# Filler matmuls added to the TensorE instruction stream, with a new evenly spread step kind in the schedule string

A Trainium2 kernel in raw Bass, reviewed for correctness before it was run.

## The reference

~~~python
import numpy as np
import jax
import jax.numpy as jnp
def _softmax(x, axis=-1):
    return jax.nn.softmax(x, axis=axis)
def _gelu(x):
    return jax.nn.gelu(x, approximate=True)
def _silu(x):
    return jax.nn.silu(x)
def _sigmoid(x):
    return jax.nn.sigmoid(x)
def _layernorm(x, axis=-1, eps=1e-5):
    m = jnp.mean(x, axis=axis, keepdims=True)
    v = jnp.var(x, axis=axis, keepdims=True)
    return (x - m) / jnp.sqrt(v + eps)
def _scatter_add(tgt, idx, src, axis=0):
    return tgt.at[idx].add(src)
def _segment_sum(src, seg, n):
    return jax.ops.segment_sum(src, seg, n)
kernel_name = 'mk_adj_preln_d2_adj_64_d6db37'
def setup_inputs(seed: int = 0):
    np.random.seed(seed)
    _w = jnp.asarray
    def _rec_inputs():
        import jax
        import jax.numpy as jnp
        _gk = jax.random.key(seed)
        x = -0.0005207 + 1.001 * jax.random.normal(jax.random.fold_in(_gk, 1), (16, 1024, 64), jnp.float32)
        _w = (1.0 + jnp.arange(1024, dtype=jnp.float32)) ** -0.5
        _w = _w / _w.mean()
        _pij = jnp.clip(0.00390625 * _w[:, None] * _w[None, :], 0.0, 1.0)
        _a = jax.random.uniform(jax.random.fold_in(_gk, 2), (16, 1024, 1024)) < _pij
        _a = jnp.logical_or(_a, jnp.eye(1024, dtype=bool))
        _af = _a.astype(jnp.float32)
        _af = _af * jax.random.uniform(jax.random.fold_in(_gk, 3), (16, 1024, 1024), jnp.float32, 0.05, 1)
        adj = _af
        _nm = jnp.ones((16, 1024), dtype=bool)
        nodemask = _nm
        return x, adj, nodemask
    x, adj, nodemask = _rec_inputs()
    def _L0_gnn_setup():
        import jax, jax.numpy as jnp
        import numpy as np
        key = jax.random.key(seed)
        k1, k2 = jax.random.split(key)
        B, N, D = (8, 4096, 64)
        x = jax.random.normal(k1, (B, N, D), dtype=jnp.float32)
        A = jax.random.uniform(k2, (B, N, N), dtype=jnp.float32)
        return {'x': x, 'A': A}
    _L0_gnn_all = _L0_gnn_setup()
    _L0_gnn_in = {k: v for k, v in _L0_gnn_all.items() if k in ()}
    del _L0_gnn_all
    def _L1_gnn_setup():
        import jax, jax.numpy as jnp
        import numpy as np
        B, N, C, H = (8, 512, 64, 128)
        T, K = (10, 2)
        TAUS = (0.25, 0.5, 0.75)
        WTS = (0.25, 0.5, 0.25)
        EPS_GIN = 0.0
        AVG_DEG = 32.0
        key = jax.random.key(seed)
        ks = jax.random.split(key, 6)
        x = jax.random.normal(ks[0], (B, N, C), jnp.float32)
        u = jax.random.uniform(ks[1], (B, N, N))
        a = u < AVG_DEG / N
        adj = jnp.maximum(a, jnp.swapaxes(a, 1, 2)).astype(jnp.float32)
        mask = jax.random.bernoulli(ks[2], 0.9, (B, N))
        W1 = jax.random.normal(ks[3], (C, H), jnp.float32) / np.float32(np.sqrt(C))
        b1 = jnp.zeros((H,), jnp.float32)
        W2 = jax.random.normal(ks[4], (H, C), jnp.float32) / np.float32(np.sqrt(H))
        b2 = jnp.zeros((C,), jnp.float32)
        return {'x': x, 'adj': adj, 'mask': mask, 'W1': W1, 'b1': b1, 'W2': W2, 'b2': b2}
    _L1_gnn_all = _L1_gnn_setup()
    _L1_gnn_in = {k: v for k, v in _L1_gnn_all.items() if k in ('W1', 'b1', 'W2', 'b2', )}
    del _L1_gnn_all
    return {
        "x": x,
        "adj": adj,
        "nodemask": nodemask,
        "L1_gnn_W1": _L1_gnn_in["W1"],
        "L1_gnn_b1": _L1_gnn_in["b1"],
        "L1_gnn_W2": _L1_gnn_in["W2"],
        "L1_gnn_b2": _L1_gnn_in["b2"],
    }
def reference(x, adj, nodemask, L1_gnn_W1, L1_gnn_b1, L1_gnn_W2, L1_gnn_b2):
    import jax
    import jax.numpy as jnp
    def _L0_gnn_ref(x, A):
        import jax, jax.numpy as jnp
        import numpy as np
        deg = jnp.clip(jnp.sum(A, axis=2, keepdims=True), 1.0, None)
        A_norm = A / deg
        messages = jnp.matmul(A_norm, x)
        return messages
    def _L1_gnn_ref(x, adj, mask, W1, b1, W2, b2):
        import jax, jax.numpy as jnp
        import numpy as np
        B, N, C, H = (8, 512, 64, 128)
        T, K = (10, 2)
        TAUS = (0.25, 0.5, 0.75)
        WTS = (0.25, 0.5, 0.25)
        EPS_GIN = 0.0
        AVG_DEG = 32.0
        Bc, Nc, Cc = x.shape
        eye = jnp.eye(Nc, dtype=bool)
        adj_ = jnp.where(eye, 1.0, adj)
        neigh = (adj_ > 0) & ~eye
        ni = neigh.astype(jnp.int32)
        rank = jnp.cumsum(ni, axis=-1) - ni
        nb = ni.sum(-1)
        skip = jnp.where(nb > T, (nb + K - 1) // K, 1)
        skip = jnp.maximum(skip, 1)
        sk = skip[:, :, None]
        rem = neigh & (sk > 1) & (rank % sk == sk - 1) & mask[:, :, None]
        rem = rem | jnp.swapaxes(rem, 1, 2)
        adj_d = jnp.where(rem, 0.0, adj_)
        nd = adj_d > 0
        vals = jnp.where(nd[..., None], x[:, None, :, :], jnp.inf)
        s = jnp.sort(vals, axis=2)
        nv = nd.sum(2)
        agg = jnp.zeros_like(x)
        for tau, w in zip(TAUS, WTS):
            pos = jnp.asarray(tau, x.dtype) * jnp.maximum(nv - 1, 0).astype(x.dtype)
            lo = jnp.floor(pos).astype(jnp.int32)
            hi = jnp.ceil(pos).astype(jnp.int32)
            frac = (pos - lo.astype(x.dtype))[..., None]
            idx_lo = jnp.broadcast_to(lo[:, :, None, None], (Bc, Nc, 1, Cc))
            idx_hi = jnp.broadcast_to(hi[:, :, None, None], (Bc, Nc, 1, Cc))
            v_lo = jnp.take_along_axis(s, idx_lo, axis=2)[:, :, 0, :]
            v_hi = jnp.take_along_axis(s, idx_hi, axis=2)[:, :, 0, :]
            agg = agg + jnp.asarray(w, x.dtype) * (v_lo + frac * (v_hi - v_lo))
        agg = jnp.where(nv[..., None] > 0, agg, 0.0)
        out = (1.0 + EPS_GIN) * x + agg
        h = jax.nn.relu(out @ W1 + b1)
        y = h @ W2 + b2
        return y * mask[..., None].astype(y.dtype)
    h = jnp.maximum(_layernorm(x, axis=-1), 0.0)
    x = x + _L0_gnn_ref(h, adj)
    h = jnp.maximum(_layernorm(x, axis=-1), 0.0)
    x = x + _L1_gnn_ref(h, adj, nodemask, L1_gnn_W1, L1_gnn_b1, L1_gnn_W2, L1_gnn_b2)
    return x
_drawn_inputs = setup_inputs
def setup_inputs(seed=0):
    import zlib
    import numpy as np
    out = dict(_drawn_inputs(seed))
    spreads = {'L1_gnn_b1': (0.0, 0.1), 'L1_gnn_b2': (0.0, 0.1)}
    factors = {}
    for name, (base, spread) in spreads.items():
        noise = np.random.default_rng([zlib.crc32(name.encode()), seed]).standard_normal(out[name].shape)
        drawn = base * np.exp(spread * noise) if base else spread * noise
        out[name] = jnp.asarray(drawn.astype(out[name].dtype))
    for name, factor in factors.items():
        out[name] = (out[name] * factor).astype(out[name].dtype)
    return out
~~~

## The kernel before

This version passed the check below.

Parts that the change does not touch are left out, as marked.

~~~python
import itertools
from collections import Counter
from contextlib import ExitStack
import concourse.bass as bass
from concourse import mybir
ALU = mybir.AluOpType
ACT = mybir.ActivationFunctionType
F32 = mybir.dt.float32
F16 = mybir.dt.float16
I32 = mybir.dt.int32
AX = mybir.AxisListType.X
B, N, C, H = 16, 1024, 64, 128
P = 128
T = N // P
NP = B // 2
TAUS = (0.25, 0.5, 0.75)
WTS = (0.25, 0.5, 0.25)
HSCALE = 4096.0
BIG = 1.0e9
NOMATCH = 9999.0
COLS = 512
RING = 3
TB = 3
ORDER = (
    "XnMnnUAMMMDWDDUDDAMAMAWRDDADMAUAMDADDUDDRANUUMANDDWNADDgUUUUDUAMMMkDSSSSDSSDMMUSDSDRAUMUWAUhADAMRDDl"
    "DDADDUUDNDiDHTbDDgADNUBNXkSMnnMMDDUSUWUSUDSShMSnAAAbHASUDMMUSrDTMRBUUDMcMDDDDfiALDWDrlDFUfRMDADDAADN"
    "DAUcFLcLFcMLLFFgFLkcNNAdMFFSSFWdSSSmccVRUUdmLLMAmeddemmmLcDdLFSddFdFmmSmUdUedAAKDmKSelUedDhMctDMDRWA"
    "MKDKDDmFNDVdKmDNTADcDDDFXUHmdFeDNDLndieKdmLgKDbDmcdecmLLLddFmFBkFdSSSSSGmSScSGFnmdndKtFFmeUmMMcLUeAc"
    "dcAvFHvAfbUMtrKWUmoDMDpDdDFTRimMteMAADBUMDFrtmdDApdDUUmQAMWtDpehmQWtQFDeARLDADQcFDUtFMUQALtMcLlKDDDQ"
    "tDpFDcNQtMFQUFNJNcftLpghtkMQULcLFFFQUtAcLpDUdmdSQJtDSmdmFSSRQdAtDDttAQLMSmetDddSSFabJlVMtmcmtUetAMJU"
    "etdQdtASLtttdmtDRFcMDDDmVQUeQJNdmmAecQQWATDLtDdNdQDKQQNcFUKDQXmDDDpAFWdFDpDQcHigmQFcQQmEFdkenLGEmSEL"
    "eddLLmFmndbEnddSSeSSUmFBFeMmSMmdctrUMFmdEALmSecDeKKcmdSKELcKMEDHDtTURADFidDEFFDMLtdDvmtBrEdMKvtoEAAD"
    "eFtMmDWUUmAMtQDDDDEcFDcKdFDcmQDKLOhUAQDRDWQpetMAFKtFFLQMcgpULQUlLJMtGFLNOQFFQtQUdkUMUSmbNQQhSScSUmdJ"
    "AQURLMJNDSAUMJdtdLtAApDDUAlXcmdpUDDtSSmttfSMfDJdDteRLDepAtMQFmtdtpDDpWtDLDDHNDgAtANmDcmtWDUtDQeNmFDF"
    "LdmLAQtednQmadQcndnUTkmeUSSFdSQtMcbSSFFdUQVKLtLtcQtpiQQMSMMKQUVRSQmBSAdcQFmQHDEedcAFKcdMAUADFUmmderT"
    "dKAKmMEtWmeDddDMDKBcLdmEieDEmDDFFAFKemLDDDDFDdmKEtcADtddcFmvrDDRvUMFeELEogdmmeEdDDthmmcFEKAlNLMFtkpt"
    "NEEpLcFMNMtFQGUUcWQAQSSDheUDLtlSDSLLMASSSQtSpDFQKFRQQUccMUHALJQtFQtUDdFFMdMMtQttmLApGmJQtDmdQcFOORtX"
    "NpJdteQTAUWdtaDNdDtDQdemtdmcDmDDDmNDJgQbnmQWdetefAFFdmDLtLDVUeUmFDJntDQtQcdnAMtQttidkmmSKcQtdSSKtQAS"
    "ApQMFFLpLMUcBUpfdSMQcQUSFQdmmHQEeSSdeRAAmEdtmcdFrdWLmAFdDbeDMmUEmDcEAKLLTUKKKDDmFceeLFdDEMcFiEEmDMtd"
    "tLFEDDULMKcDBRvtDdmvmrEtdFoAFMtcDmeFcQEdtEmDQADQdFmKetUUlhFWMtMeDDFcFDFKQcDVtQMOFGNAGFQAgJFtpddkQcmQ"
    "JQmMSaSLMNSSKRmhLtdNQtLdcQtmQcJtdLeFtSdetDpFSSAmttUUUJFlSDdATdcDLMDJmmDtdLtceUemdRMQpFAtmDeQmQtFNADF"
    "LQmdHtiDDQtKdDLUXtKQDDcNmLUtQLdtNQpDWbpOmnDtUAdpFnQQUUQnKpfBAQAUFmDpDDDMQQEgMFtdMkSWSeAmLdemLEESKHSc"
    "DmDMSUdSeKmLcSebLSEdcUdLdrDAKcDDEDTmDeRFmAUFFMmdEEMicFBEDFtdErtWdFtmccADAKOmvLeMvDtdEFoUcdmdKtLDMDDm"
    "ARFtLeDhEFMmDAtDpDlpFDcQteNFFMKMQtQcQNQtgUFkMQFWFLcAUQLUSUUDSUDSfVKAcNDMQSMRdDJdSQSMAtJtQAtASmStQMmL"
    "VDthWFdRADcGGpQttlNamdtLdpeNFJtmDeDtmNtXDdDDDDOetUcQHDDTdpnmFAmdJmpiVtmWUdeDngJDQmdAQLtdAQeDtfFQULLd"
    "FptKtncbtKmQkSMFULQpcKSdLmMMccQQSdQQLFQFQQSSmEBFAdemKMcmeedmtUHRKfUbDdDESEmMmddEcFeSmFeAFddimLLKdMUU"
    "tSrLFFDdmcTtcDVBDDrAmvmDKAvdEEoMLUtMARFDDEEWetKGpKdtDmDAedpDEcFtOFEDcQDEFmceMQtUFhQmAMQcFtUOJFQLDDMp"
    "DDFlJQJNAtQMQLgtckFFQpSUQptcmWQdmSdKNdcQtdeLFtNmedcmtFdtdtdSpLUeLmmpGAUtFQtcSQmDDJQJdpSSRmtdDtDFAetD"
    "dtQmmdLMttaeFFQQKmQmmAttLLhStQcdtDFASVFdQUQKQLfTDQAdFULmQiHDDbQEWMfeeDldDMDmEBceEmDccDmEmKdcdddDDVtK"
    "MFEFFrRmmEeedDLDEFLENccKtNLgmNEkSdLSvtSvoEFmSpFdKmmSpdebKpEKKtQQetQdQdtiemmQtpQpJGLFtQQtKSpJtQQQJQtc"
    "cFtFQQtcFQStJcthtFtlFGptpFtFFJdtddQmctmmQetcQdmdcmtQtttdtetFmmQtdFecQmddeFmHQdmmFQQSdQeFcmdFTmdmKadQ"
    "EBcecKFdcrKmddeEcFemOeKmdddFcdKKmFFOmetcKFmdmcEtvdKvtFoQmmQtmdtppKtQVFFQQtQEdQmeLtQtQLdQtQKmteVQteEQ"
    "JtEtOEEEJGtpGJQtEppLQtEJLLtJtLQQQLttLLLtttQtttttQQaQQOQQQpppEEEEEEELEEOfEEOfLLLL"
)
ROW = N + 2 * C + 2 * C + 32
R_H1, R_X1, R_ND, R_NB, R_DST, R_MK, R_DUMP = (
    N, N + 2 * C, N + 4 * C, N + 4 * C + 2, N + 4 * C + 4, N + 4 * C + 6, N + 4 * C + 8)
FEAT = R_DUMP - R_X1
BLOCKS = {"b1": (0, 128, 384), "hub": (1, 0, 128), "b2a": (0, 512, 256), "b2b": (1, 768, 256)}
LANES1 = [384, 384, 384, 384, 360, 208, 112, 48]
LANES2 = [512, 512, 352, 160]
CHUNKS = (
    [[("b1", d, 1, LANES1[d])] for d in range(1, 5)] + [[("b1", d, 1, LANES1[d]) for d in range(5, 8)]]
    + [[("hub", d, 1, 128) for d in range(1, 5)], [("hub", d, 1, 128) for d in range(5, 9)],
       [("hub", d, 1, 128) for d in range(9, 12)] + [("hub", d, 1, 64) for d in range(12, 14)],
       [("hub", 14, 2, 64), ("hub", 32, 16, 8), ("hub", 48, 16, 4)],
       [("hub", 16, 8, 32), ("hub", 24, 8, 16), ("hub", 64, 32, 2)]]
    + [[("b2a", 1, 1, 256), ("b2a", 2, 1, 256)], [("b2a", 3, 1, 160)], [("b2b", 1, 1, 256), ("b2b", 2, 1, 96)]])
def by_slots(c):
    pieces = CHUNKS[c]
    if pieces[0][0] == "b1" or len(pieces) < 2 or any(nd > 1 for _, _, nd, _ in pieces):
        return None
    n = max(i for i in range(len(pieces)) if sum(nn for _, _, _, nn in pieces[:i]) <= 256)
    return pieces[:n], pieces[n:]
OF = {"b1": [0, 1, 2, 3, 4], "hub": [5, 6, 7, 8, 9], "b2a": [10, 11], "b2b": [12]}
GROUPS = {"b1": "b1", "hub": "hub", "b2a": "b2", "b2b": "b2"}
HUB_LANES = 184
HUB_LISTS = [(0, 56, 128), (16, 12, 32), (32, 46, 8), (48, 2, 8), (64, 54, 2), (80, 10, 2), (96, 44, 2), (112, 0, 2)]
HUB_EMPTY = [(12, 4, 120, 64), (8, 8, 28, 16), (0, 16, 6, 4), (0, 16, 44, 2), (0, 16, 0, 2)]
HUB_PARTS = [(32, 96, 16), (8, 24, 32), (2, 6, 64), (0, 2, 128)]
SPREAD = [(14, 2, 64), (16, 8, 32), (24, 8, 16), (32, 16, 8), (48, 16, 4), (64, 32, 2)]
IOTAS = {d: sum(nd * nn for _, nd, nn in SPREAD[:i]) for i, (d, _, _) in enumerate(SPREAD)}
IOTAS_N = sum(nd * nn for _, nd, nn in SPREAD)
NETS = {
    "b1": [[(0, 1), (2, 3)], [(4, 5), (6, 7)], [(0, 2), (1, 3)], [(4, 6), (5, 7)], [(1, 2), (5, 6)],
           [(0, 4), (1, 5)], [(2, 6), (3, 7)], [(2, 4), (3, 5)], [(1, 2), (3, 4)], [(5, 6)]],
    "b2": [[(0, 1)], [(2, 3)], [(0, 2)], [(1, 3)], [(1, 2)]],
}
LANES = {"b1": LANES1, "b2": LANES2}
RANK0 = {"b1": 128, "b2": 512, "hub": 0}
COEFS = {
    "b1": [[(d, LANES1[d])] for d in range(5)] + [[(d, LANES1[d]) for d in range(5, 8)]],
    "b2": [[(0, 512)], [(1, 512)], [(2, 352), (3, 160)]],
    "hub": [(0, 0, 4), (0, 4, 4), (0, 8, 4), (0, 12, 4), (1, 0, 16), (1, 16, 16), (2, 0, 64), (3, 0, 128)],
}
HUB_SLOTS = (16, 32, 64, 128)
CO_AT = [sum(HUB_PARTS[j][1] * HUB_SLOTS[j] for j in range(part)) for part in range(4)]
CO_N = sum(nn * slots for (_, nn, _), slots in zip(HUB_PARTS, HUB_SLOTS))
(CF_ID, CF_BIASQ, CF_WQ, CF_EPS, CF_UNMARK, CF_DST, CF_CAP, CF_BIASP, CF_STEP, CF_DUMP, CF_BACK, CF_SKIP, CF_HALF,
 CF_N) = (0, 128, 131, 134, 135, 136, 144, 152, 155, 172, 174, 176, 178, 179)
STEPS = (-1, 1, 2, 3, 4, 5, 6, 7, 8, 11, 12, 16, 24, 32, 48, 64, 2 * N)
CLASSES = len(STEPS) - 1
COEFS_N = 3 * P
def packed(d, b, rt):
    return 16 * (rt - 1) + 2 * d + b if rt < 4 else 48 + 8 * (rt - 4) + 2 * d + b
(CH_ID, CH_4K, CH_OFF, CH_SEL, CH_PRE, CH_REST) = range(6)
MARK_UP = 1023.5
UNMARK = MARK_UP - 1.0
def merge_stages(n):
    p = 1
    while p < n:
        k = p
        while k >= 1:
            yield p, k
            k //= 2
        p *= 2
def halvings(n):
    return [(p, k) for p, k in merge_stages(n)]
def stage_views(x, p, k):
    if k == p:
        v = x.rearrange("q (b h p) n -> q b h (p n)", h=2, p=p)
        return v[:, :, 0, :], v[:, :, 1, :], None
    c = 2 * p // k
    v = x.rearrange("q (b c k) n -> q b c (k n)", c=c, k=k)
    return v[:, :, 1:c - 1:2, :], v[:, :, 2:c:2, :], v[:, :, 0:c:c - 1, :]
HUB_STAGES = [(16, p, k) for p, k in merge_stages(16)]
# ... lines 127 to 141 left out
def strands():
# ... lines 143 to 158 left out
        for part in range(3):
            add("N", "n1", g, b, part)
        for c, kind in (("h", "hi"), ("l", "lo"), ("g", "cls"), ("k", "key")):
            add(c, kind, g, b)
        add("b", "tab", g, b)
        for k in range(T):
            add("S", "sca", g, b, k)
        for c, kind in (("H", "hub"), ("T", "thin"), ("i", "find"), ("B", "rank"), ("r", "take")):
            add(c, kind, g, b)
    def fill(g, blk):
        _, r0, width = BLOCKS[blk]
        for rt in range(r0 // P, (r0 + width) // P):
            for b in range(2):
                add("L", "ldr", g, b, rt)
                add("c", "cn", g, b, rt)
                add("F", "pos", g, b, rt)
            add("F", "turn", g, rt)
    def coefficients(g):
        for b in range(2):
            add("f", "ldf", g, b)
            add("V", "dgv", g, b)
        add("v", "nvt", g)
        add("v", "nvr", g)
        add("o", "co", g)
        for ch in range(2):
            add("G", "flg", g, ch)
        add("a", "any", g)
    def weigh(g, blk):
        n = len(COEFS[blk])
        for i in range(n):
            add("p" if blk == "hub" else "Q", "cr", g, blk, i)
            if blk != "hub":
                add("Q", "wm", g, blk, i)
        if blk == "hub":
            for part in range(len(HUB_PARTS)):
                add("Q", "wm", g, blk, part)
            add("Q", "red", g)
        add("Q", "wz", g, blk)
    def finish(g):
        add("E", "ov", g)
        for ch in range(2):
            for b in range(2):
                add("E", "f1", g, b, ch)
            add("E", "f2", g, ch)
            add("E", "yt", g, ch)
            add("E", "mk", g, ch)
        for ch in range(2):
            add("O", "out", g, ch)
    for g in range(NP):
        add("X", "lx", g)
        for part in range(3):
            add("n", "n0", g, part)
        for b in range(2):
            prepare(g, b)
        for blk in BLOCKS:
            fill(g, blk)
        coefficients(g)
        for c in range(len(CHUNKS)):
            for half in range(2):
                add("d", "gd", g, c, half)
                add("m", "gm", g, c, half)
            add("e", "gc", g, c)
        for c, blk in (("K", "b1"), ("J", "b2")):
            for i in range(len(NETS[blk])):
                add(c, "cmp", g, blk, i)
        add("t", "slf", g)
        for i in range(len(HUB_STAGES)):
            add("t", "bat", g, i)
        for blk in COEFS:
            weigh(g, blk)
        finish(g)
    return s
def plan():
    pl = Plan()
    strand = strands()
    at = dict.fromkeys(strand, 0)
    for c in ORDER:
        kind, *a = strand[c][at[c]]
        at[c] += 1
        if kind in ("cum", "pos", "turn", "key", "tab", "nvt", "nvr", "flg", "f1", "f2"):
            pl.use("T", kind, *a)
        elif kind == "gd" and a[2] == 0:
            pl.use("G", *a[:2])
        elif kind == "cr":
            pl.use("S", *a)
            pl.s_left.append((kind, *a) if a[1] == "hub" else ("wm", *a))
        elif kind == "yt" or kind == "wm" and a[1] != "hub" and a[2] == 0:
            pl.m_left.append(("mk", *a) if kind == "yt" else ("wz", *a[:2]))
        pl.do(kind, *a)
        if (kind, *a) == ("n0", 0, 0):
            pl.do("start")
    return pl
class Once:
    def __init__(self, e):
        self.e, self.had = e, {}
    def wait_ge(self, sem, value):
        if self.had.get(id(sem), 0) < value:
            self.e.wait_ge(sem, value)
            self.had[id(sem)] = value
class Tally:
    def __init__(self):
        self.n = 0
    def up(self):
        self.n += 1
        return 1
def program(nc, x_d, adjt_d, mask_d, w1_d, b1_d, w2_d, b2_d, cf_d, ch_d, ci_d, sel_d, um_d, row_d, rank_d, h1_d, out_d):
    with ExitStack() as ctx:
        def sb(name, shape, dt=F32):
            return ctx.enter_context(nc.sbuf_tensor(name, shape, dt))
        def sem(name):
            return ctx.enter_context(nc.semaphore(name))
        psT = ctx.enter_context(nc.psum_tensor("psT", [P, TB, 512], F32))
        ps = {k: ctx.enter_context(nc.psum_tensor("ps" + k, [P, 512], F32)) for k in ("L", "S", "G0", "G1", "M")}
        X = sb("X", [P, 2, T, C])
        H0A = sb("H0A", [P, 2 * T, C + 1])
        XC = sb("XC", [P, 2 * T, C])
        HL = sb("HL", [P, 2, 3, T, C], F16)
        AT = sb("AT", [P, RING, 2, COLS])
        NEIT = sb("NEIT", [P, 2 * T * COLS], F16)
        UM = sb("UM", [P, COLS], F16)
        CB = sb("CB", [P, T])
        HB = sb("HB", [P, ROW], F16)
        HSK = sb("HSK", [P, 8])
        NW = sb("NW", [P, 8], F16)
        FOUND = sb("FOUND", [P, 8], mybir.dt.uint32)
        JI = sb("JI", [P, 2], I32)
        RK = sb("RK", [P, 2], I32)
        ADR = sb("ADR", [P, 4], I32)
        BACK = sb("BACK", [P, 2])
        AT2 = sb("AT2", [P, 4])
        GONE = sb("GONE", [P, 1], F16)
        FLO = sb("FLO", [P, 2], F16)
        VR = sb("VR", [P, T, ROW], F16)
        RR = sb("RR", [P, 2, R_X1], F16)
        CO = sb("CO", [P, CO_N])
        FR = sb("FR", [P, 4, T, FEAT], F16)
        POS = [sb("POSA", [P, 2, T, 384], F16), sb("POSB", [P, 2, T, 256], F16)]
        OHB = sb("OHB", [P, 2, 2, 4 * COLS], F16)
        HUB = sb("HUB", [P, 2 * 16 * HUB_LANES])
        WA = {"b1": sb("W8", [P, 10, 384]), "b2": sb("W4", [P, 5, 512])}
        Z = sb("Z", [P, 2, N])
        COEF = sb("COEF", [P, COEFS_N], F16)
        RQ = sb("RQ", [P, 2, COEFS_N], F16)
        NV = sb("NV", [P, 2 * T])
        NVT = sb("NVT", [2 * T, P], F16)
        GE = sb("GE", [P, T, CLASSES + 1], F16)
        IN = sb("IN", [P, T, CLASSES], F16)
        AHEAD = sb("AHEAD", [P, T, CLASSES], F16)
        PLACE = sb("PLACE", [P, T, CLASSES], F16)
        SEL = sb("SEL", [2 * T, COEFS_N], F16)
        HID = sb("HID", [P, 2, 512])
        JUNK = sb("JUNK", [P, 2, N], mybir.dt.int8)
        ROWS = sb("ROWS", [1, N], F16)
        ANY = sb("ANY", [1, NP])
        ANYS = sb("ANYS", [1, 2 * NP])
        CF = sb("CF", [P, CF_N])
        CH = sb("CH", [P, 6, P], F16)
        CI = sb("CI", [P, IOTAS_N], F16)
# ... lines 317 to 320 left out
        MK = sb("MK", [P, B * T], F16)
        ST = sb("ST", [P, 6, 3 * T])
        SK = sb("SK", [P, 8, T])
        RS = sb("RS", [P, T])
        RT = sb("RT", [T, P], I32)
        IDX = sb("IDX", [P, 2, T], I32)
        FLC = sb("FLC", [P, 2, T], F16)
        FB = sb("FB", [P, 16])
        FT = sb("FT", [P, 10], F16)
        FI = sb("FI", [P, 6], I32)
        FK = sb("FK", [1, 4], I32)
        MARK = sb("MARK", [P, 1])
        idf = CF[:, CF_ID:CF_ID + P]
        idh = CH[:, CH_ID, :]
        MU8 = HID[:, 1, 0:P // 4].bitcast(mybir.dt.uint8)
        RED = HUB[:, 2 * 16 * HUB_LANES - P:2 * 16 * HUB_LANES]
# ... lines 337 to 346 left out
        CONST = 12 * 16
# ... lines 348 to 371 left out
        MADE = {(g, blk): 1 + max(nth["gd", g, c, 1] for c in OF[blk]) for g in range(NP) for blk in OF}
        LAST = {"b1": (1, "b2a"), "hub": (1, "b2b"), "b2a": (0, "b1"), "b2b": (0, "hub")}
        GATHERED = {(g, blk): 1 + max(nth["gm", g, c, 1] for c in OF[blk]) for g in range(NP) for blk in OF}
        ROWED = {g: 1 + max(nth[s] for s in steps if s[0] == "cr" and s[1] == g) for g in range(NP)}
        SUMMED = {(s[1], s[2]): 1 + i for i, s in enumerate(s for s in steps if s[0] == "wz" and s[2] != "hub")}
        WZED = {g: 1 + max(nth["wz", g, blk] for blk in RANK0) for g in range(NP)}
        FLAGS = 2 * 16
# ... lines 379 to 459 left out
        def tensor(e):
# ... lines 461 to 467 left out
            def messages(g, b, hf, kp):
# ... lines 469 to 474 left out
                for kk in range(2):
                    for t in range(4):
                        m = e.matmul(ps["L"][:, 65 * t:65 * t + 65], AT[:, n % RING, kk, t * P:t * P + P],
                                     H0A[:, T * b + 2 * kp + kk, :], start=(kp == kk == t == 0),
                                     stop=(kp == 3 and kk == 1 and t == 3), skip_group_check=True)
                m.then_inc(p_msg, 1)
            def ranks_up(g, b, t, ch):
# ... lines 482 to 484 left out
                for kk in range(4):
                    at = COLS * (4 * ch + kk) + P * (t % 4)
                    m = e.matmul(o[:, kk * P:COLS], half(t // 4)[:, at:at + P], UM[:, 0:COLS - kk * P],
                                 start=(kk == 0), stop=(kk == 3), skip_group_check=True)
                m.then_inc(t_full, 1)
            def nodes_ahead(g, b):
                w.wait_ge(o_cls, 2 * g + b + 1)
                o = t_free("key", g, b)[:, 0:T * CLASSES].rearrange("p (t c) -> p t c", c=CLASSES)
                ones = UM[:, P:2 * P]
                e.matmul(o, CH[:, CH_PRE, :], GE[:, :, 0:CLASSES], start=True, stop=False, skip_group_check=True)
                for t in range(T - 1):
                    e.matmul(o[:, t + 1:T, :], ones, GE[:, t, 0:CLASSES].unsqueeze(1).to_broadcast([P, T - 1 - t, CLASSES]),
                             start=False, stop=False, skip_group_check=True)
                for t in range(1, T):
                    e.matmul(o[:, 0:t, :], ones, GE[:, t, 1:CLASSES + 1].unsqueeze(1).to_broadcast([P, t, CLASSES]),
                             start=False, stop=False, skip_group_check=True)
                e.matmul(o, CH[:, CH_REST, :], GE[:, :, 1:CLASSES + 1], start=False, stop=True,
                         skip_group_check=True).then_inc(t_full, 1)
            def ranks_turned(g, b):
                w.wait_ge(v_rank, 2 * g + b + 1)
                e.transpose(t_free("tab", g, b)[0:T, 0:P], RS[:, :], idf).then_inc(t_full, 1)
            def positions_up(g, b, rt):
# ... lines 507 to 509 left out
                for k in range(T):
                    m = e.transpose(o[:, k * P:k * P + P], RR[:, n % 2, k * P:k * P + P], idh)
                m.then_inc(t_full, 1)
            def turn(g, rt):
                o = t_free("turn", g, rt)
                for b in range(2):
                    n = nth["ldr", g, b, rt]
                    w.wait_ge(d_row[n % 2], 16 * (n // 2 + 1))
                    h1 = RR[:, n % 2, R_H1:R_H1 + 2 * C].bitcast(F32)
                    m = e.matmul(o[C * b:C * b + C, 0:P], h1, idf, start=True, stop=True, skip_group_check=True)
                m.then_inc(t_full, 1)
            def valid_up(g):
                w.wait_ge(a_cn, 2 * T * (g + 1))
                e.transpose(t_free("nvt", g)[0:2 * T, 0:P], NV[:, :], idf).then_inc(t_full, 1)
            def valid_rows(g):
                w.wait_ge(t_empty, t_use("nvt", g) + 1)
                o = t_free("nvr", g)
                for j in range(3):
                    m = e.matmul(o[:, j * P:j * P + P], SEL[:, j * P:j * P + P], NVT[:, :], start=(j == 0),
                                 stop=(j == 2), skip_group_check=True)
                m.then_inc(t_full, 1)
            def flags(g, ch):
                w.wait_ge(o_flag, 2 * (g + 1))
                o = t_free("flg", g, ch)
                for j in range(4):
                    for b in range(2):
                        m = e.matmul(o[0:32, j * P:j * P + P], FLC[:, b, 4 * ch + j:4 * ch + j + 1].to_broadcast([P, 32]),
                                     idh, start=(j == 0 and b == 0), stop=False, skip_group_check=True)
                for b in range(2):
                    m = e.matmul(o[0:32, :], FLO[:, b:b + 1].to_broadcast([P, 32]),
                                 UM[:, P:P + 1].to_broadcast([P, COLS]), start=False, stop=(b == 1), skip_group_check=True)
                m.then_inc(t_full, 1)
            def gather(g, c, half):
                u, n = bank["G", g, c], nth["gd", g, c, half]
                bk, cols = ps[f"G{u % 2}"], sum(nd * nn for _, _, nd, nn in CHUNKS[c])
                w.wait_ge(v_oh, n + 1)
                w.wait_ge(v_lo, 2 * (g + 1))
# ... lines 547 to 549 left out
                if parts:
                    first, own = (sum(nn for _, _, _, nn in p) for p in parts)
                    at, cols = (first, own) if half else (0, first)
                    for k in range(T):
                        for part in range(2):
                            for b in range(2):
                                m = e.matmul(bk[C * b:C * b + C, at:at + cols], HL[:, part, (2 * g + b) % 3, k, :],
                                             OHB[:, n % 2, b, k * cols:k * cols + cols], start=(k == 0 and part == 0),
                                             stop=(k == T - 1 and part == 1), skip_group_check=True)
                    m.then_inc(p_gm, 1)
                    return
                for kk in range(4):
                    k = 4 * half + kk
                    for part in range(2):
                        for b in range(2):
                            m = e.matmul(bk[C * b:C * b + C, 0:cols], HL[:, part, (2 * g + b) % 3, k, :],
                                         OHB[:, n % 2, b, kk * cols:kk * cols + cols],
                                         start=(k == 0 and part == 0), stop=(k == T - 1 and part == 1),
                                         skip_group_check=True)
                m.then_inc(p_gm, 1)
            def coef_rows(g, blk, i):
                u = bank["S", g, blk, i]
                bk = ps["S"]
                w.wait_ge(o_coef, g + 1)
                if u:
                    w.wait_ge(*s_left(u - 1))
                r0 = RANK0[blk]
                if blk == "hub":
                    part, d0, nd = COEFS[blk][i]
                    r0, nn, _ = HUB_PARTS[part]
                    if part >= 2:
                        for n in range(nn):
                            for b in range(2):
                                ov = bk[C * b:C * b + C, 0:nd * nn].rearrange("p (d n) -> p d n", n=nn)
                                at = P * b + r0 + n
                                m = e.matmul(ov[:, :, n], COEF[:, at:at + 1].to_broadcast([P, C]),
                                             CH[:, CH_SEL, 0:nd], start=(n == 0), stop=(n == nn - 1),
                                             skip_group_check=True)
                        m.then_inc(p_cr, 1)
                        return
                    pieces = [(d, d, r0, P + r0, nn) for d in range(d0, d0 + nd)]
                else:
                    pieces = [(packed(d, 0, (r0 + n) // P), packed(d, 1, (r0 + n) // P), 2 * P, 2 * P, min(P, nn - n))
                              for d, nn in COEFS[blk][i] for n in range(0, nn, P)]
                at = 0
                for j, (d0, d1, c0, c1, nn) in enumerate(pieces):
                    for b, d, c in ((0, d0, c0), (1, d1, c1)):
                        m = e.matmul(bk[C * b:C * b + C, at:at + nn], CH[:, CH_SEL, d:d + 1].to_broadcast([P, C]),
                                     COEF[:, c:c + nn], start=(j == 0), stop=(j == len(pieces) - 1),
                                     skip_group_check=True)
                    at += nn
                m.then_inc(p_cr, 1)
            def add_slots(g, blk, i):
                w.wait_ge(v_wm, nth["wm", g, blk, i] + 1)
                if i == 0:
                    if m_use:
                        w.wait_ge(*m_left(m_use - 1))
                last = len(LANES[blk]) - 1
                for d, nn in COEFS[blk][i]:
                    m = e.matmul(ps["M"][:, 0:nn], idf, WA[blk][:, FINAL[blk][d], 0:nn], start=(d == 0), stop=(d == last),
                                 skip_group_check=True)
                if d == last:
                    m.then_inc(p_ws, 1)
            def first_product(g, b, ch):
                w.wait_ge(v_ov, g + 1)
                o = t_free("f1", g, b, ch)
                e.matmul(o, W1[C * b:C * b + C, :], Z[C * b:C * b + C, g % 2, 512 * ch:512 * ch + 512], start=True,
                         stop=True).then_inc(t_full, 1)
            def second_product(g, ch):
                o = t_free("f2", g, ch)
                for b in range(2):
                    w.wait_ge(t_empty, t_use("f1", g, b, ch) + 1)
                    m = e.matmul(o[C * b:C * b + C, :], W2[:, :], HID[:, b, :], start=True, stop=True,
                                 skip_group_check=True)
                m.then_inc(t_full, 1)
            def turn_back(g, ch):
                w.wait_ge(t_empty, t_use("f2", g, ch) + 1)
                if m_use:
                    w.wait_ge(*m_left(m_use - 1))
                for j in range(4):
                    at = 512 * ch + j * P
                    m = e.transpose(ps["M"][:, j * P:j * P + P], Z[:, g % 2, at:at + P], idf)
                m.then_inc(p_yt, 1)
            w.wait_ge(d_const, CONST)
            for kind, *a in steps:
                if kind == "start":
                    w.wait_ge(v_mkf, 1)
                    e.transpose(ps["M"][:, 0:P], HID[:, 0, 0:P], idf).then_inc(p_mask, 1)
                    w.wait_ge(v_mk, 1)
                elif kind == "msg":
                    messages(*a)
                elif kind == "cum":
                    ranks_up(*a)
                elif kind == "key":
                    nodes_ahead(*a)
                elif kind == "tab":
                    ranks_turned(*a)
                elif kind == "pos":
                    positions_up(*a)
                elif kind == "turn":
                    turn(*a)
                elif kind == "nvt":
                    valid_up(*a)
                elif kind == "nvr":
                    valid_rows(*a)
                elif kind == "flg":
                    flags(*a)
                elif kind == "gm":
                    gather(*a)
                elif kind == "cr":
                    coef_rows(*a)
                elif kind == "wm" and a[1] != "hub":
                    add_slots(*a)
                    m_use += a[2] == 0
                elif kind == "f1":
                    first_product(*a)
                elif kind == "f2":
                    second_product(*a)
                elif kind == "yt":
                    turn_back(*a)
                    m_use += 1
        MOVES, FINAL = {}, {}
        for blk, spares in (("b1", 3), ("b2", 2)):
            n = len(LANES[blk])
            loc, spare = {d: d - 1 for d in range(1, n)}, list(range(n - 1, n - 1 + spares))
            for i, pair in enumerate(NETS[blk]):
                moves = []
                for hi, lo in pair:
                    dst = spare.pop(0)
                    top = spare.pop(0) if hi not in loc else loc[hi]
                    moves.append((loc.get(hi), loc[lo], top, dst, LANES[blk][lo]))
                    loc[hi] = top
                for (hi, lo), (_, old, _, dst, _) in zip(pair, moves):
                    loc[lo] = dst
                    spare.append(old)
                MOVES[blk, i] = moves
            FINAL[blk] = loc
        def lists(buf, at, size, lanes):
            return buf[:, at:at + size * lanes].rearrange("p (d n) -> p d n", n=lanes)
        L16 = [lists(h, 0, 16, HUB_LANES) for h in hb]
        L32 = [lists(hb[1], 0, 32, 44), lists(hb[1], 1408, 32, 44)]
        L64 = [lists(hb[1], 1408, 64, 10), lists(hb[1], 1408 + 640, 64, 10)]
        L128 = [lists(hb[1], 1408, 128, 2), lists(hb[1], 1408 + 256, 128, 2)]
        def buffers(i):
            size, p, k = HUB_STAGES[i]
            bufs = {16: L16, 32: L32, 64: L64, 128: L128}[size]
            if size == 16:
                return bufs[i % 2], bufs[1 - i % 2]
            j = sum(1 for s_ in HUB_STAGES[:i] if s_[0] == size)
            return bufs[1 - j % 2], bufs[j % 2]
        MOVED = [sum(1 for _, p, k in HUB_STAGES[:i + 1] if k != p) for i in range(len(HUB_STAGES))]
        def normed(layer, n):
            if layer == 0:
                return XC[:, :, :], H0A[:, :, 0:C], slice(0, 2 * T)
            return XC[:, T * (n % 2):T * (n % 2) + T, :], feat(VR, R_H1, C), slice(2 * T, 3 * T)
        def scalar(e):
            w, own = Once(e), Tally()
            def deviation(layer, n, part):
                cen, sq, at = normed(layer, n)
                if part == 0:
                    w.wait_ge(cen_made[layer], n + 1)
                    e.activation(sq, cen, ACT.Square).then_inc(a_sq[layer], 1)
                elif part == 1:
                    w.wait_ge(v_var[layer], n + 1)
                    e.activation(ST[:, 3, at], ST[:, 2, at], ACT.Sqrt, bias=CF[:, CF_EPS:CF_EPS + 1],
                                 scale=1.0 / C).then_inc(a_sd[layer], 1)
            def ranked(g, b, t, ch):
                u = t_use("cum", g, b, t, ch)
                w.wait_ge(t_full, u + 1)
# ... lines 719 to 798 left out
            def out_of_g(g, c):
                u = bank["G", g, c]
                bk = ps[f"G{u % 2}"]
                w.wait_ge(p_gm, nth["gm", g, c, 1] + 1)
                blk, = [GROUPS[n] for n, cs in OF.items() if c in cs]
# ... lines 804 to 830 left out
            def hub_weights(g, i):
# ... lines 832 to 835 left out
                if g:
                    w.wait_ge(v_wm, nth["wm", g - 1, "hub", part] + 1)
                e.activation(CO[:, at:at + nd * nn], ps["S"][:, 0:nd * nn], ACT.Copy).then_inc(a_co, 1)
            def hub_self(g):
                w.wait_ge(t_empty, turned(g, "hub"))
# ... lines 841 to 918 left out
            for dst, src in (
                    (CF[:, :], cf_d), (CH[:, :, :], ch_d), (CI[:, :], ci_d), (SEL[:, :], sel_d), (UM[:, :], um_d),
                    (W1[0:C, :], w1_d), (W1[C:P, :], w1_d), (W2[:, :], w2_d),
                    (B1[:, :], b1_d.rearrange("(h o) -> h o", o=1)),
# ... lines 923 to 969 left out
        def vector(e):
# ... lines 971 to 1004 left out
            def turned_mask():
                w.wait_ge(d_const, CONST)
                e.tensor_copy(HID[:, 0, 0:P], MU8).then_inc(v_mkf, 1)
                w.wait_ge(p_mask, 1)
                e.tensor_copy(MK[:, :], ps["M"][:, 0:P]).then_inc(v_mk, 1)
            def second_norm(g, b, part):
                if part == 0:
# ... lines 1012 to 1021 left out
            def result(g, b, t0):
                lv = ps["L"][:, 0:260].rearrange("p (t c) -> p t c", c=65)
                dg = ST[:, 5, 4 * (t0 // 4):4 * (t0 // 4) + 4]
                w.wait_ge(p_msg, nth["msg", g, b, t0 // 4, 3] + 1)
# ... lines 1026 to 1111 left out
            def weigh(g, blk, i):
                if blk == "hub":
# ... lines 1114 to 1121 left out
                    return
                bk = ps["S"]
                w.wait_ge(p_cr, nth["cr", g, blk, i] + 1)
                at = 0
# ... lines 1126 to 1164 left out
            def total(g, blk):
# ... lines 1166 to 1169 left out
                else:
                    w.wait_ge(p_ws, SUMMED[g, blk])
                    src = ps["M"][:, 0:LANES[blk][0]]
                zz = Z[:, g % 2, r0:r0 + src.shape[1]]
                e.scalar_tensor_tensor(out=zz, in0=zz, scalar=1.0 / HSCALE, in1=src, op0=ALU.mult, op1=ALU.add).then_inc(
                    v_wz, 1)
            def masked(g, ch):
                mk = FR[:, 2 * (g % 2):2 * (g % 2) + 2, 4 * ch:4 * ch + 4, R_MK - R_X1:R_MK - R_X1 + 2].bitcast(F32)
                w.wait_ge(p_yt, 2 * g + ch + 1)
                e.tensor_tensor(Z[:, g % 2, 512 * ch:512 * ch + 512].rearrange("p (t b c) -> p t b c", b=2, c=C),
                                ps["M"][:, :].rearrange("p (t b c) -> p t b c", b=2, c=C),
                                mk.rearrange("p b t o -> p t b o").to_broadcast([P, 4, 2, C]), ALU.mult).then_inc(v_fa, 1)
            def overflow(g):
# ... lines 1183 to 1574 left out
def kernel(x, adj, nodemask, L1_gnn_W1, L1_gnn_b1, L1_gnn_W2, L1_gnn_b2):
    import numpy as np
    import concourse.bacc as bacc
    from concourse.bass_utils import run_bass_kernel_spmd
    nc = bacc.Bacc("TRN2", target_bir_lowering=False, num_devices=1, dynamic_dma_scratch_size=4096)
    cf, ch, ci, sel, um = constants()
    given = {
# ... lines 1582 to 1586 left out
    for name, a in given.items():
        a = np.ascontiguousarray(a)
        arrays[f"in_{name}"] = a
        args.append(nc.dram_tensor(f"in_{name}", a.shape, mybir.dt.from_np(a.dtype),
                                   kind="ExternalInput").ap())
    rows = [nc.dram_tensor(f"rows{i}", (N, ROW), F16, kind="Internal").ap() for i in range(B)]
    ranks = [nc.dram_tensor(f"ranks{i}", (N, 1), I32, kind="Internal").ap() for i in range(B)]
    h1 = nc.dram_tensor("h1", (B, N, C), F32, kind="Internal").ap()
    out = nc.dram_tensor("out_0", (B * N, C), F32, kind="ExternalOutput").ap()
# ... lines 1596 to 1599 left out
~~~

## The change

The change keeps TensorE active through stretches where it would wait for other engines, so that its clock gate stays released and the real matmuls run at the full rate. Sixteen small steps per graph pair, each of four fp16 matmuls of 252 columns, are spread at even distances through `ORDER`. They write a part of the message bank that no other code uses, columns 260 to 511 of `ps["L"]`, and nobody reads the result. They pass `start=False` so that the sums being built in columns 0 to 259 keep their written-bits.

~~~diff
--- before.py
+++ after.py
@@ -20,38 +20,41 @@
 NOMATCH = 9999.0
 COLS = 512
 RING = 3
 TB = 3
+BUSY = 16
 ORDER = (
-    "XnMnnUAMMMDWDDUDDAMAMAWRDDADMAUAMDADDUDDRANUUMANDDWNADDgUUUUDUAMMMkDSSSSDSSDMMUSDSDRAUMUWAUhADAMRDDl"
-    "DDADDUUDNDiDHTbDDgADNUBNXkSMnnMMDDUSUWUSUDSShMSnAAAbHASUDMMUSrDTMRBUUDMcMDDDDfiALDWDrlDFUfRMDADDAADN"
-    "DAUcFLcLFcMLLFFgFLkcNNAdMFFSSFWdSSSmccVRUUdmLLMAmeddemmmLcDdLFSddFdFmmSmUdUedAAKDmKSelUedDhMctDMDRWA"
-    "MKDKDDmFNDVdKmDNTADcDDDFXUHmdFeDNDLndieKdmLgKDbDmcdecmLLLddFmFBkFdSSSSSGmSScSGFnmdndKtFFmeUmMMcLUeAc"
-    "dcAvFHvAfbUMtrKWUmoDMDpDdDFTRimMteMAADBUMDFrtmdDApdDUUmQAMWtDpehmQWtQFDeARLDADQcFDUtFMUQALtMcLlKDDDQ"
-    "tDpFDcNQtMFQUFNJNcftLpghtkMQULcLFFFQUtAcLpDUdmdSQJtDSmdmFSSRQdAtDDttAQLMSmetDddSSFabJlVMtmcmtUetAMJU"
-    "etdQdtASLtttdmtDRFcMDDDmVQUeQJNdmmAecQQWATDLtDdNdQDKQQNcFUKDQXmDDDpAFWdFDpDQcHigmQFcQQmEFdkenLGEmSEL"
-    "eddLLmFmndbEnddSSeSSUmFBFeMmSMmdctrUMFmdEALmSecDeKKcmdSKELcKMEDHDtTURADFidDEFFDMLtdDvmtBrEdMKvtoEAAD"
-    "eFtMmDWUUmAMtQDDDDEcFDcKdFDcmQDKLOhUAQDRDWQpetMAFKtFFLQMcgpULQUlLJMtGFLNOQFFQtQUdkUMUSmbNQQhSScSUmdJ"
-    "AQURLMJNDSAUMJdtdLtAApDDUAlXcmdpUDDtSSmttfSMfDJdDteRLDepAtMQFmtdtpDDpWtDLDDHNDgAtANmDcmtWDUtDQeNmFDF"
-    "LdmLAQtednQmadQcndnUTkmeUSSFdSQtMcbSSFFdUQVKLtLtcQtpiQQMSMMKQUVRSQmBSAdcQFmQHDEedcAFKcdMAUADFUmmderT"
-    "dKAKmMEtWmeDddDMDKBcLdmEieDEmDDFFAFKemLDDDDFDdmKEtcADtddcFmvrDDRvUMFeELEogdmmeEdDDthmmcFEKAlNLMFtkpt"
-    "NEEpLcFMNMtFQGUUcWQAQSSDheUDLtlSDSLLMASSSQtSpDFQKFRQQUccMUHALJQtFQtUDdFFMdMMtQttmLApGmJQtDmdQcFOORtX"
-    "NpJdteQTAUWdtaDNdDtDQdemtdmcDmDDDmNDJgQbnmQWdetefAFFdmDLtLDVUeUmFDJntDQtQcdnAMtQttidkmmSKcQtdSSKtQAS"
-    "ApQMFFLpLMUcBUpfdSMQcQUSFQdmmHQEeSSdeRAAmEdtmcdFrdWLmAFdDbeDMmUEmDcEAKLLTUKKKDDmFceeLFdDEMcFiEEmDMtd"
-    "tLFEDDULMKcDBRvtDdmvmrEtdFoAFMtcDmeFcQEdtEmDQADQdFmKetUUlhFWMtMeDDFcFDFKQcDVtQMOFGNAGFQAgJFtpddkQcmQ"
-    "JQmMSaSLMNSSKRmhLtdNQtLdcQtmQcJtdLeFtSdetDpFSSAmttUUUJFlSDdATdcDLMDJmmDtdLtceUemdRMQpFAtmDeQmQtFNADF"
-    "LQmdHtiDDQtKdDLUXtKQDDcNmLUtQLdtNQpDWbpOmnDtUAdpFnQQUUQnKpfBAQAUFmDpDDDMQQEgMFtdMkSWSeAmLdemLEESKHSc"
-    "DmDMSUdSeKmLcSebLSEdcUdLdrDAKcDDEDTmDeRFmAUFFMmdEEMicFBEDFtdErtWdFtmccADAKOmvLeMvDtdEFoUcdmdKtLDMDDm"
-    "ARFtLeDhEFMmDAtDpDlpFDcQteNFFMKMQtQcQNQtgUFkMQFWFLcAUQLUSUUDSUDSfVKAcNDMQSMRdDJdSQSMAtJtQAtASmStQMmL"
-    "VDthWFdRADcGGpQttlNamdtLdpeNFJtmDeDtmNtXDdDDDDOetUcQHDDTdpnmFAmdJmpiVtmWUdeDngJDQmdAQLtdAQeDtfFQULLd"
-    "FptKtncbtKmQkSMFULQpcKSdLmMMccQQSdQQLFQFQQSSmEBFAdemKMcmeedmtUHRKfUbDdDESEmMmddEcFeSmFeAFddimLLKdMUU"
-    "tSrLFFDdmcTtcDVBDDrAmvmDKAvdEEoMLUtMARFDDEEWetKGpKdtDmDAedpDEcFtOFEDcQDEFmceMQtUFhQmAMQcFtUOJFQLDDMp"
-    "DDFlJQJNAtQMQLgtckFFQpSUQptcmWQdmSdKNdcQtdeLFtNmedcmtFdtdtdSpLUeLmmpGAUtFQtcSQmDDJQJdpSSRmtdDtDFAetD"
-    "dtQmmdLMttaeFFQQKmQmmAttLLhStQcdtDFASVFdQUQKQLfTDQAdFULmQiHDDbQEWMfeeDldDMDmEBceEmDccDmEmKdcdddDDVtK"
-    "MFEFFrRmmEeedDLDEFLENccKtNLgmNEkSdLSvtSvoEFmSpFdKmmSpdebKpEKKtQQetQdQdtiemmQtpQpJGLFtQQtKSpJtQQQJQtc"
-    "cFtFQQtcFQStJcthtFtlFGptpFtFFJdtddQmctmmQetcQdmdcmtQtttdtetFmmQtdFecQmddeFmHQdmmFQQSdQeFcmdFTmdmKadQ"
-    "EBcecKFdcrKmddeEcFemOeKmdddFcdKKmFFOmetcKFmdmcEtvdKvtFoQmmQtmdtppKtQVFFQQtQEdQmeLtQtQLdQtQKmteVQteEQ"
-    "JtEtOEEEJGtpGJQtEppLQtEJLLtJtLQQQLttLLLtttQtttttQQaQQOQQQpppEEEEEEELEEOfEEOfLLLL"
+    "XnMnnUAMMMDWDDUDDAMAMAWzRDDADMAUAMDADDUDDRANUUzMANDDWNADDgUUUUDUAMMMkDzSSSSDSSDMMUSDSDRAUMUWAzUhADAM"
+    "RDDlDDADDUUDNDiDHzTbDDgADNUBNXkSMnnMMDDUzSUWUSUDSShMSnAAAbHASUDMzMUSrDTMRBUUDMcMDDDDfiAzLDWDrlDFUfRM"
+    "DADDAADNDAUzcFLcLFcMLLFFgFLkcNNAdMzFFSSFWdSSSmccVRUUdmLLMAzmeddemmmLcDdLFSddFdFmmzSmUdUedAAKDmKSelUe"
+    "dDhMcztDMDRWAMKDKDDmFNDVdKmDzNTADcDDDFXUHmdFeDNDLndizeKdmLgKDbDmcdecmLLLddFzmFBkFdSSSSSGmSScSGFnmdnz"
+    "dKtFFmeUmMMcLUeAcdcAvFzHvAfbUMtrKWUmoDMDpDdDFTzRimMteMAADBUMDFrtmdDApzdDUUmQAMWtDpehmQWtQFDeAzRLDADQ"
+    "cFDUtFMUQALtMcLlzKDDDQtDpFDcNQtMFQUFNJNczftLpghtkMQULcLFFFQUtAczLpDUdmdSQJtDSmdmFSSRQdAztDDttAQLMSme"
+    "tDddSSFabJzlVMtmcmtUetAMJUetdQdtASzLtttdmtDRFcMDDDmVQUeQJzNdmmAecQQWATDLtDdNdQDKQzQNcFUKDQXmDDDpAFWd"
+    "FDpDzQcHigmQFcQQmEFdkenLGEmSzELeddLLmFmndbEnddSSeSSzUmFBFeMmSMmdctrUMFmdEALzmSecDeKKcmdSKELcKMEDHDzt"
+    "TURADFidDEFFDMLtdDvmtBzrEdMKvtoEAADeFtMmDWUUmzAMtQDDDDEcFDcKdFDcmQDKLzOhUAQDRDWQpetMAFKtFFLQzMcgpULQ"
+    "UlLJMtGFLNOQFFQtzQUdkUMUSmbNQQhSScSUmdJzAQURLMJNDSAUMJdtdLtAApDzDUAlXcmdpUDDtSSmttfSMfzDJdDteRLDepAt"
+    "MQFmtdtpDDzpWtDLDDHNDgAtANmDcmtWDzUtDQeNmFDFLdmLAQtednQmazdQcndnUTkmeUSSFdSQtMcbzSSFFdUQVKLtLtcQtpiQ"
+    "QMSMzMKQUVRSQmBSAdcQFmQHDEezdcAFKcdMAUADFUmmderTdKAzKmMEtWmeDddDMDKBcLdmEizeDEmDDFFAFKemLDDDDFDdmKzE"
+    "tcADtddcFmvrDDRvUMFeEzLEogdmmeEdDDthmmcFEKAlNzLMFtkptNEEpLcFMNMtFQGUzUcWQAQSSDheUDLtlSDSLLMAzSSSQtSp"
+    "DFQKFRQQUccMUHAzLJQtFQtUDdFFMdMMtQttmLAzpGmJQtDmdQcFOORtXNpJdtzeQTAUWdtaDNdDtDQdemtdmczDmDDDmNDJgQbn"
+    "mQWdetefAzFFdmDLtLDVUeUmFDJntDQtQzcdnAMtQttidkmmSKcQtdSSzKtQASApQMFFLpLMUcBUpfdSzMQcQUSFQdmmHQEeSSde"
+    "RAAzmEdtmcdFrdWLmAFdDbeDMmUzEmDcEAKLLTUKKKDDmFceeLzFdDEMcFiEEmDMtdtLFEDDULzMKcDBRvtDdmvmrEtdFoAFMztc"
+    "DmeFcQEdtEmDQADQdFmKeztUUlhFWMtMeDDFcFDFKQcDzVtQMOFGNAGFQAgJFtpddkQczmQJQmMSaSLMNSSKRmhLtdNzQtLdcQtm"
+    "QcJtdLeFtSdetDpzFSSAmttUUUJFlSDdATdcDLzMDJmmDtdLtceUemdRMQpFAtzmDeQmQtFNADFLQmdHtiDDQztKdDLUXtKQDDcN"
+    "mLUtQLdtNzQpDWbpOmnDtUAdpFnQQUUQznKpfBAQAUFmDpDDDMQQEgMFztdMkSWSeAmLdemLEESKHSczDmDMSUdSeKmLcSebLSEd"
+    "cUdzLdrDAKcDDEDTmDeRFmAUFFzMmdEEMicFBEDFtdErtWdFtmzccADAKOmvLeMvDtdEFoUcdzmdKtLDMDDmARFtLeDhEFMmDzAt"
+    "DpDlpFDcQteNFFMKMQtQzcQNQtgUFkMQFWFLcAUQLUSUzUDSUDSfVKAcNDMQSMRdDJdzSQSMAtJtQAtASmStQMmLVDtzhWFdRADc"
+    "GGpQttlNamdtLdzpeNFJtmDeDtmNtXDdDDDDOeztUcQHDDTdpnmFAmdJmpiVtzmWUdeDngJDQmdAQLtdAQeDtzfFQULLdFptKtnc"
+    "btKmQkSMzFULQpcKSdLmMMccQQSdQQLFzQFQQSSmEBFAdemKMcmeedmztUHRKfUbDdDESEmMmddEcFezSmFeAFddimLLKdMUUtSr"
+    "LFzFDdmcTtcDVBDDrAmvmDKAvdzEEoMLUtMARFDDEEWetKGpKzdtDmDAedpDEcFtOFEDcQDEFzmceMQtUFhQmAMQcFtUOJFQzLDD"
+    "MpDDFlJQJNAtQMQLgtckzFFQpSUQptcmWQdmSdKNdcQztdeLFtNmedcmtFdtdtdSpLUzeLmmpGAUtFQtcSQmDDJQJdzpSSRmtdDt"
+    "DFAetDdtQmmdLMzttaeFFQQKmQmmAttLLhStQzcdtDFASVFdQUQKQLfTDQAdFzULmQiHDDbQEWMfeeDldDMDzmEBceEmDccDmEmK"
+    "dcdddDDVztKMFEFFrRmmEeedDLDEFLEzNccKtNLgmNEkSdLSvtSvoEFzmSpFdKmmSpdebKpEKKtQQeztQdQdtiemmQtpQpJGLFtQ"
+    "QtzKSpJtQQQJQtccFtFQQtcFQzStJcthtFtlFGptpFtFFJdtdzdQmctmmQetcQdmdcmtQtttzdtetFmmQtdFecQmddeFmHQdzmmF"
+    "QQSdQeFcmdFTmdmKadQzEBcecKFdcrKmddeEcFemOeKzmdddFcdKKmFFOmetcKFmdmzcEtvdKvtFoQmmQtmdtppKtQzVFFQQtQEd"
+    "QmeLtQtQLdQtQzKmteVQteEQJtEtOEEEJGtpGzJQtEppLQtEJLLtJtLQQQLtztLLLtttQtttttQQaQQOQQQpzppEEEEEEELEEOfE"
+    "EOfLLLLz"
 )
 ROW = N + 2 * C + 2 * C + 32
 R_H1, R_X1, R_ND, R_NB, R_DST, R_MK, R_DUMP = (
     N, N + 2 * C, N + 4 * C, N + 4 * C + 2, N + 4 * C + 4, N + 4 * C + 6, N + 4 * C + 8)
@@ -226,8 +229,10 @@
             add("t", "bat", g, i)
         for blk in COEFS:
             weigh(g, blk)
         finish(g)
+        for i in range(BUSY):
+            add("z", "fil", g, i)
     return s
 def plan():
     pl = Plan()
     strand = strands()
@@ -629,8 +634,11 @@
                 for j in range(4):
                     at = 512 * ch + j * P
                     m = e.transpose(ps["M"][:, j * P:j * P + P], Z[:, g % 2, at:at + P], idf)
                 m.then_inc(p_yt, 1)
+            def keep_busy(g, i):
+                for j in range(4):
+                    e.matmul(ps["L"][:, 260:512], idh, UM[:, 0:252], start=False, stop=(j == 3), skip_group_check=True)
             w.wait_ge(d_const, CONST)
             for kind, *a in steps:
                 if kind == "start":
                     w.wait_ge(v_mkf, 1)
@@ -643,8 +651,10 @@
                 elif kind == "key":
                     nodes_ahead(*a)
                 elif kind == "tab":
                     ranks_turned(*a)
+                elif kind == "fil":
+                    keep_busy(*a)
                 elif kind == "pos":
                     positions_up(*a)
                 elif kind == "turn":
                     turn(*a)
~~~

## The check

The check is the build for the chip, then a run in the instruction-level simulator with its race detector on. The run must end, and the outputs must be finite and agree with the reference within bounds. The ways it can end:

A. it passes
B. a data race: two accesses to the same memory (SBUF, PSUM or DRAM) that nothing orders, a PSUM bank conflict among them
C. a semaphore race: a wait that different increments can meet, or an increment or clear that is not ordered with a wait and can change what the wait sees
D. deadlock or hang: instructions wait on each other for ever, whether the build finds the cycle, the simulator stops, or the run times out
E. NaN or inf turns up in an output or on the way
F. wrong values: finite, but they differ from the reference by more than the check allows
G. a read of memory that was never written or still holds another tile's data, or an access out of bounds
H. the build refuses the kernel: no space, an operand or instruction that the hardware rules do not allow, or a check of the builder such as low-precision accumulation
I. the chip stops the program with an error

## The review, before the run

**Schedule bookkeeping.** The old string has 28 lines of 100 characters and one of 80, so 2880 steps. The new letter `z` comes about every 22.5 steps, which gives 128, and `add("z", "fil", g, i)` supplies 8 × 16 = 128. `plan()` sends `fil` straight to `pl.do`, so it takes no turn of `psT`, `G`, `S` or `M`. The fillers raise no semaphore and wait on none, so no count in any `wait_ge` changes. No new deadlock or semaphore race is visible.

**Operands.** `idh` is [128, 128] fp16 and `UM[:, 0:252]` is [128, 252] fp16. Both are constants covered by `w.wait_ge(d_const, CONST)` before the loop. The output is 252 fp32 columns, and 260 + 252 = 512 ends exactly at the bank's edge. This is legal and in bounds.

**Written-bits.** `start=False` clears nothing, so the open message group in columns 0 to 259 is not disturbed. The message group's own `start=(kp == kk == t == 0)` clears the whole bank's bits, so the next filler overwrites and later ones add. The values are never read. The `stop` flag has no effect on the data, and the group check is skipped.

**Order within TensorE.** Fillers and messages run on one in-order engine, on disjoint columns, so the message sums are unchanged. Wrong values in the arithmetic are unlikely.

**Bank L against VectorE.** This is the place that deserves the least trust. `result` waits on `p_msg` and then reads `lv = ps["L"][:, 0:260]`. `keep_busy` writes `ps["L"][:, 260:512]` on all 128 partitions. The columns are disjoint, but the bank and all four quadrants are the same.

The Trainium skill's "PSUM — Partial Sum Buffer" page says that a TensorE write and a VectorE read of one bank and quadrant at the same time collide even at disjoint columns. It adds that guarding must go by bank and quadrant, not by address.

Most other uses of a PSUM bank in the visible TensorE code have a guard, such as `t_free`, `s_left(u - 1)` or `m_left(m_use - 1)`. `keep_busy` has no guard at all.

Whether some other wait covers it depends on where the fillers fall. They are safe between the first and last message step of a group, assuming the elided head of `messages` waits for the previous drain. They are exposed after the last message step (`kp == 3`) until TensorE next waits on something VectorE signals after its read.

The string starts `XnMnnUAMMMDWDDUDDAMAMAWzRDD`. The strand definitions for `A` and `R` are elided, but four `A` precede the first `R` and four more precede the second. That fits four `kp` steps followed by one drain. On that reading, the very first `z` falls after the fourth message step and before the drain.

In such a window TensorE goes from the message matmul that raises `p_msg` to the four fillers with no wait for VectorE's read. That same increment releases VectorE to read the bank. Four fillers of 252 columns last about 420 ns at 2.4 GHz and twice that cold, long enough to overlap the read. There are 32 message groups in all and the spacing takes no account of them, so other fillers probably meet the same window.

A wait for the drain of the last finished group, or a bank of its own, would close this. All eight banks are already taken: three in `psT` and five in `ps`.

The remaining doubt is whether the detector judges PSUM by bank or by byte. By bytes, nothing overlaps and the version would pass.

Chances: A 0.19, B 0.74, C 0.01, D 0.01, E 0.01, F 0.01, G 0.01, H 0.01, I 0.01.

Forecast: B

## The result

The version failed with a data race.

~~~text
PsumBankConflict: PSUM bank conflict (core 0): PE WRITE(psL) and the earlier DVE READ(psL) both use PSUM bank 3, partitions 0-31, and nothing orders them: the earlier instruction is DVE instruction #23 and engine PE is only synchronized with DVE instructions through #20. Two engines may not access one 2048-byte PSUM bank within the same 32-partition quadrant at the same time, reads included and whether or not their bytes overlap (here partitions 0-127 on DVE and 0-127 on PE): the bank is one single-ported RAM per partition and the hardware does not arbitrate. On trn2 the NEFF runs to completion and NRT reports TRAINIUM_NC_ERROR_TYPE_PSUM_COLLISION (NRT_EXEC_COMPLETED_WITH_ERR, code 1004), a colliding read can return corrupted data and a colliding Activation or DVE write is mostly dropped; measured for every pairing of a PE write, an Activation read or write and a DVE read or write in one block, clean across quadrants and across banks. Order the two with a semaphore wait, or put them on different banks. (neuron-cc's scheduler fences such pairs, in a pass concourse does not run; Tile serializes the accesses to each PSUM bank.)
Prior Instruction I-17398 : DVE TensorTensor wait:S[v_in]>=7 out=[dt.float32@XC_set+256:[[1024, 128], [1, 256]]] in=[dt.float32@psL_set:[[512, 128], [65, 4], [1, 64]], dt.float32@ST_set+124:[[144, 128], [1, 4], [0, 64]]] op=AluOpType.mult  update:S[v_l]++1
Current Instruction I-196 :  PE Matmult out=[dt.float32@psL_set+260:[[512, 128], [1, 252]]] in=[dt.float16@UM_set:[[512, 128], [1, 252]], dt.float16@CH_set:[[768, 128], [1, 128]]] start_tensor_calc=False stop_tensor_calc=False tile_size=(128, 128) tile_position=(0, 0) 
~~~

## The repair

A later version passed the same check. Against the failing version:

~~~diff
--- before.py
+++ after.py
@@ -236,18 +236,20 @@
 def plan():
     pl = Plan()
     strand = strands()
     at = dict.fromkeys(strand, 0)
     for c in ORDER:
         kind, *a = strand[c][at[c]]
         at[c] += 1
         if kind in ("cum", "pos", "turn", "key", "tab", "nvt", "nvr", "flg", "f1", "f2"):
             pl.use("T", kind, *a)
+        elif kind == "fil":
+            pl.bank["T", kind, *a] = pl.uses["T"]
         elif kind == "gd" and a[2] == 0:
             pl.use("G", *a[:2])
         elif kind == "cr":
             pl.use("S", *a)
             pl.s_left.append((kind, *a) if a[1] == "hub" else ("wm", *a))
         elif kind == "yt" or kind == "wm" and a[1] != "hub" and a[2] == 0:
             pl.m_left.append(("mk", *a) if kind == "yt" else ("wz", *a[:2]))
         pl.do(kind, *a)
         if (kind, *a) == ("n0", 0, 0):
@@ -630,20 +632,21 @@
             def turn_back(g, ch):
                 w.wait_ge(t_empty, t_use("f2", g, ch) + 1)
                 if m_use:
                     w.wait_ge(*m_left(m_use - 1))
                 for j in range(4):
                     at = 512 * ch + j * P
                     m = e.transpose(ps["M"][:, j * P:j * P + P], Z[:, g % 2, at:at + P], idf)
                 m.then_inc(p_yt, 1)
             def keep_busy(g, i):
-                for j in range(4):
-                    e.matmul(ps["L"][:, 260:512], idh, UM[:, 0:252], start=False, stop=(j == 3), skip_group_check=True)
+                o = t_free("fil", g, i)
+                for j in range(2):
+                    e.matmul(o, idh, UM[:, :], start=True, stop=True)
             w.wait_ge(d_const, CONST)
             for kind, *a in steps:
                 if kind == "start":
                     w.wait_ge(v_mkf, 1)
                     e.transpose(ps["M"][:, 0:P], HID[:, 0, 0:P], idf).then_inc(p_mask, 1)
                     w.wait_ge(v_mk, 1)
                 elif kind == "msg":
                     messages(*a)
                 elif kind == "cum":
~~~

## Which parts matter

Each of these was run through the same check:

- only the part of the repair at lines 245 to 245 (from `elif kind == "gd" and a[2] == 0:`) of the failing version: failed with a data race, as before

## Why

The fault is the new body of `keep_busy`: `e.matmul(ps["L"][:, 260:512], idh, UM[:, 0:252], start=False, ...)`, issued with no wait of its own. Columns 260 to 511 are unused by other code, but they lie in the same 2048-byte bank as the message sums in columns 0 to 259. The output covers all 128 partitions, so all four quadrants are shared too.

VectorE drains that bank in `result`, through `lv = ps["L"][:, 0:260]`. It starts after `p_msg` has been raised by the last matmul of a message group. The reported read has the pattern `[65, 4], [1, 64]` on `psL` and ends with `update:S[v_l]++1`.

Its second input starts at `ST` element 124. A row of `ST` has 3·T = 24 elements, so row 5 starts at 120 and the offset inside it is 4. In `dg = ST[:, 5, 4 * (t0 // 4):4 * (t0 // 4) + 4]` that means `t0 // 4 == 1`, the drain of the second half of a graph. The output at `XC` element 256 is slot 4 of 64 columns, which agrees.

The order of events is therefore as follows. TensorE finishes a second-half group and raises `p_msg`, and VectorE starts its read as DVE instruction #23. TensorE then reaches a filler in its own stream. Nothing it has waited on covers #23, for the message says it is synchronized only through #20. The filler writes the bank with no order against the read. In the filler itself, neither `v_l` nor any other semaphore is waited on.

The repair moves the filler out of `ps["L"]`. `o = t_free("fil", g, i)` takes a slot of `psT` and, judging by its name and its other uses, waits until that slot's previous reader is done. `t_free` itself is among the lines left out.

In `plan()`, `pl.bank["T", kind, *a] = pl.uses["T"]` appears to give the filler the number of the next real use without taking a turn. The following `cum`, `pos`, `f1` or other user then gets the same slot. It runs later on the same engine, and since the filler takes no turn and raises no semaphore, the counts of `t_full` and `t_empty` stay as they were. This is a cure: the conflicting write is gone from the bank, and the new write goes through the existing guard.

Recording the number alone does nothing. The run with only the `plan()` lines failed with the same race, because the old `keep_busy` never looks the number up. The `keep_busy` half alone was not run; it would ask for a use that was never recorded.

The move from four matmuls of 252 columns to two of 512 keeps the load nearly equal (1008 against 1024 columns) and has no part in the cure. `start=True` is also not what orders the accesses. It is harmless here because the visible `psT` users are transposes or begin with a starting matmul.

A smaller alternative would keep the bank and wait, before each filler, for the `v_l` value of the last finished group. This was not run, and it could deadlock where a filler stands ahead of that drain in `ORDER` and VectorE first needs later TensorE work.

The evidence does not settle which `z` of `ORDER` was hit, since the strand definitions of the message and drain letters are left out. It also does not show how many other fillers lack an order, because only one pair was reported.

## On a chip

Yes, whenever the two accesses really overlap in time. The Trainium skill's page "PSUM — Partial Sum Buffer" reports that a TensorE write and a VectorE read on one bank and quadrant raise `PSUM_COLLISION` (status 1004) even at disjoint columns, and that colliding reads mostly return wrong data, which here would be the message sums. No run shown establishes how often this kernel would hit the overlap.

## The review in hindsight

The forecast was right. The deciding step was "The columns are disjoint, but the bank and all four quadrants are the same", followed by the observation that `keep_busy` has no guard while most other visible bank uses do. The statement that fillers are exposed after the last message step until TensorE waits on something VectorE signals after its read is the condition the tool reported.

One step cannot be confirmed from the code printed: "the very first `z` falls after the fourth message step and before the drain". It was marked as a reading of letters whose definitions are left out. The reported pair is a different one, since `ST` offset 124 belongs to a second-half drain, with the read coming before the filler. The conclusion did not depend on that placement, because the review also expected other fillers to meet the window.

The proposed cure of a bank of its own was rightly noted as unavailable. The repair found a third way by borrowing the slot of the next `psT` use.

## What to carry to other kernels

When adding a write to PSUM, ask which other engine may be reading or writing any part of that bank in the same quadrants. Unused columns of a bank are not free space, since trn2 collisions go by bank and quadrant. Work whose result nobody reads still needs a wait for the other engines' earlier accesses to that bank, and their later accesses must be ordered after it. If all banks are taken, one option, used here, is a slot rotation that already has such waits; check that the code which writes really uses the slot recorded for it, and that the slot's next reader is ordered after the write.
